# A change to a kernel

A Trainium2 kernel in raw Bass. Each change is traced through the code before it is run; then its result is given, and at the end why.

## The inputs

From the reference program:

~~~python
kernel_name = 'mk_sandwich_d1_jaxref_r2_320b6b'
_drawn_inputs = setup_inputs
def setup_inputs(seed: int=0):
    np.random.seed(seed)
    _w = jnp.asarray
    def _L0_attn_setup():
        import jax, jax.numpy as jnp
        import numpy as np
        D_MODEL = 512
        NUM_HEADS = 16
        HEAD_DIM = D_MODEL // NUM_HEADS
        ALPHA = 1.0
        key = jax.random.key(seed)
        ks = jax.random.split(key, 9)
        B, T, D = (2, 1024, D_MODEL)
        s = 1.0 / np.sqrt(D)
        inp = {'x': jax.random.normal(ks[0], (B, T, D), dtype=jnp.float32), 'Wq': jax.random.uniform(ks[1], (D, D), jnp.float32, -s, s), 'bq': jax.random.uniform(ks[2], (D,), jnp.float32, -s, s), 'Wk': jax.random.uniform(ks[3], (D, D), jnp.float32, -s, s), 'bk': jax.random.uniform(ks[4], (D,), jnp.float32, -s, s), 'Wv': jax.random.uniform(ks[5], (D, D), jnp.float32, -s, s), 'bv': jax.random.uniform(ks[6], (D,), jnp.float32, -s, s), 'Wo': jax.random.uniform(ks[7], (D, D), jnp.float32, -s, s), 'bo': jax.random.uniform(ks[8], (D,), jnp.float32, -s, s)}
        return inp
    _L0_attn_in = _L0_attn_setup()
    def _L0_ffn_setup():
        import jax, jax.numpy as jnp
        import numpy as np
        IN_FEATURES = 512
        ACT_BITS = 4
        def _hadamard(size: int) -> np.ndarray:
            h = np.array([[1.0]], dtype=np.float64)
            while h.shape[0] < size:
                h = np.block([[h, h], [h, -h]])
            return (h / np.sqrt(size)).astype(np.float32)
        def _quantize_activations(x, bits=ACT_BITS):
            pos = 2 ** (bits - 1) - 1
            neg = 2 ** (bits - 1)
            scale = jnp.clip(jnp.max(jnp.abs(jax.lax.stop_gradient(x)), axis=-1, keepdims=True), 1e-05) / pos
            q = jnp.clip(jnp.round(x / scale), -neg, pos) * scale
            return x + jax.lax.stop_gradient(q - x)
        def _ternary_quantize_ste(w):
            scale = jnp.clip(jnp.mean(jnp.abs(jax.lax.stop_gradient(w)), axis=1, keepdims=True), 1e-05)
            n = w / scale
            tern = jnp.where(n > 0.5, 1.0, jnp.where(n < -0.5, -1.0, 0.0))
            q = tern * scale
            return w + jax.lax.stop_gradient(q - w)
        key = jax.random.key(seed)
        k1, k2 = jax.random.split(key)
        x = jax.random.normal(k1, (8, 4096, IN_FEATURES), dtype=jnp.float32)
        bound = 1.0 / np.sqrt(IN_FEATURES)
        weight = jax.random.uniform(k2, (512, IN_FEATURES), dtype=jnp.float32, minval=-bound, maxval=bound)
        return {'x': x, 'weight': weight}
    _L0_ffn_in = _L0_ffn_setup()
    _d = {'L0_attn_x': _L0_attn_in['x'], 'L0_attn_Wq': _L0_attn_in['Wq'], 'L0_attn_bq': _L0_attn_in['bq'], 'L0_attn_Wk': _L0_attn_in['Wk'], 'L0_attn_bk': _L0_attn_in['bk'], 'L0_attn_Wv': _L0_attn_in['Wv'], 'L0_attn_bv': _L0_attn_in['bv'], 'L0_attn_Wo': _L0_attn_in['Wo'], 'L0_attn_bo': _L0_attn_in['bo'], 'L0_ffn_weight': _L0_ffn_in['weight']}
    _x0 = _d['L0_attn_x']
    _d['L0_attn_x'] = jax.random.normal(jax.random.fold_in(jax.random.key(seed), 1), (8, 1024, 512), dtype=_x0.dtype)
    del _x0
    return _d
def setup_inputs(seed=0):
    import zlib
    import numpy as np
    out = dict(_drawn_inputs(seed))
    spreads = {}
    factors = {}
    for name, (base, spread) in spreads.items():
        noise = np.random.default_rng([zlib.crc32(name.encode()), seed]).standard_normal(out[name].shape)
        drawn = base * np.exp(spread * noise) if base else spread * noise
        out[name] = jnp.asarray(drawn.astype(out[name].dtype))
    for name, factor in factors.items():
        out[name] = (out[name] * factor).astype(out[name].dtype)
    return out
~~~

## The kernel

This version passes the check below. Parts that the changes do not touch are left out, as marked.

~~~python
from contextlib import ExitStack
import concourse.bass as bass
from concourse import mybir
P = 128
B, T, D = 8, 1024, 512
NH, HD = 16, 32
TT = T // P
KC = D // P
HALF = T // 2
EPS = 1e-5
QMAX = 7.0
ROUND = 1.5 * 2.0 ** 23
SCALE = float(HD) ** -0.5
# ... lines 14 to 19 left out
RP = 3 * HD
SEG = 40
NSEG = (T - 1) // SEG
# ... lines 23 to 25 left out
TP = 2
# ... lines 27 to 29 left out
F16 = mybir.dt.float16
# ... lines 31 to 34 left out
def until(eng, sem, value):
    if not isinstance(value, int) or value > 0:
        eng.wait_ge(sem, value)
def fast_path(nc, x, wqT, wkT, wvT, woT, bq, bk, bv, bo, wff, had16, identity, window, ident16,
              rows_const, headsel, out, flag_sb):
    with ExitStack() as ctx:
        def sb(name, shape, dt):
            return ctx.enter_context(nc.sbuf_tensor("f_" + name, shape, dt))
        def sem(name):
            return ctx.enter_context(nc.semaphore("f_" + name))
# ... lines 45 to 47 left out
        ps_st = [ps("st0"), ps("st1")]
        ps_o = [ps("o0"), ps("o1")]
        ps_front = ps("front")
        ps_back = ps("back")
        W = {n: (sb(f"w{n}h", [P, KC, D], F16), sb(f"w{n}l", [P, KC, D], F16)) for n in "qkvo"}
        had = sb("had", [P, KC, D], F16)
# ... lines 54 to 64 stand in the diff
        identb = sb("identb", [P, P], BF16)
        window_sb = sb("window", [P, 2 * P], F32)
        sel = sb("sel", [P, 4, P], BF16)
        ones = sb("ones", [P, HD], F32)
        bo_bc = sb("bo_bc", [P, D], F32)
        ffscale_bc = sb("ffscale_bc", [P, D], F32)
        bias = sb("bias", [P, 3, KC], F32)
# ... lines 72 to 76 left out
        x2T = (sb("x2Th", [P, KC, TP * P], F16), sb("x2Tl", [P, KC, TP * P], F16))
# ... lines 78 to 81 left out
        mh = sb("mh", [P, 8 * TT], F16)
        mrow = sb("mrow", [8 * TT, P], F16)
# ... lines 84 to 112 left out
        front_turned = sem("front_turned")
        xTh_made = sem("xTh_made")
        xTl_made = sem("xTl_made")
        f_veps_made = sem("f_veps_made")
        f_rstd_made = sem("f_rstd_made")
        front_step = sem("front_step")
# ... lines 119 to 125 stand in the diff
        v_product = sem("v_product")
        v_kept = sem("v_kept")
        scored = sem("scored")
        max_found = sem("max_found")
        max_high = sem("max_high")
        min_found = sem("min_found")
# ... lines 132 to 175 left out
        wstage = [t[:].bitcast(F32).rearrange("p a n -> p (a n)").rearrange("p (c n) -> p c n", n=D)
                  for pair in xT for t in pair]
# ... lines 178 to 205 left out
        def _(sp):
            for i, src in enumerate((wqT, wkT, wvT, woT)):
                sp.dma_start(wstage[i], src.rearrange("(c p) n -> p c n", p=P)).then_inc(w_in, 16)
            sp.dma_start(ffstage, wff.rearrange("(c p) n -> p c n", p=P)).then_inc(w_in, 16)
            with nc.allow_non_contiguous_dma(reason="bias columns of 2 KiB"):
                for i, src in enumerate((bq, bk, bv)):
                    sp.dma_start(bias[:, i, :], src.rearrange("(c p) -> p c", p=P)).then_inc(w_in, 16)
# ... lines 213 to 216 left out
            sp.dma_start(window_sb[:], window).then_inc(consts_in, 16)
            sp.dma_start(sel[:], headsel).then_inc(consts_in, 16)
            for i in range(2):
                sp.dma_start(Qs[i][RP:P], rows_const[0]).then_inc(consts_in, 16)
                sp.dma_start(Ks[i][RP:P], rows_const[1]).then_inc(consts_in, 16)
            def load_front(fb, g):
# ... lines 223 to 237 stand in the diff
                    sp.dma_start(
                        Qs[g % 2][RP + part:RP + part + 1, :, :].rearrange("q r (i l) -> q (r i) l", l=P),
                        mrow[part * 4 * TT:(part + 1) * 4 * TT, :]).then_inc(max_in, 16)
            def step(b, par, g, att, front, back, ahead):
                if back:
                    sp.wait_ge(x1_made, (b - 1) * TT + (TP * g + BP))
# ... lines 244 to 246 left out
                if att:
                    max_rows(b * 4 + g, g)
                if ahead:
# ... lines 250 to 255 left out
        def _(pool):
# ... lines 257 to 264 left out
            def power(dst, src, made, value, done):
                pool.wait_ge(made, value)
                nc.gpsimd.tensor_tensor(dst, src, minus_half[:], ALU.pow).then_inc(done, 1)
            def clear_future(s, p):
                pool.wait_ge(expd, s * 16 + (4 * p + 4))
                pool.sem_inc(pool_waited, 1)
                d = PT[p % 2][:].rearrange("p r (a c) -> p r a c", c=P)[:, :, 1::2, :]
                nc.gpsimd.affine_select(out=d, in_=d, compare_op=ALU.is_ge, fill=0.0, base=0,
                                        pattern=[[0, 4], [0, 2], [1, P]],
                                        channel_multiplier=-1).then_inc(masked, 1)
            def square_of(s, i):
# ... lines 276 to 282 stand in the diff
                kb = (b - 1) * 4 + g
                k = (b - 1) * TT + TP * g
                if front:
                    power(f_rstd, f_veps, f_veps_made, b * 4 + (g + 5), f_rstd_made)
                if ahead:
                    square_of(s + 1, 0)
                    square_of(s + 1, 1)
                if back:
                    power(y_rstd, y_veps, y_veps_made, kb + (1 + BP), y_rstd_made)
                if att:
                    clear_future(s, 0)
                if back:
                    power(x_rstd, x_veps, x_veps_made, kb + (1 + BP), x_rstd_made)
                if ahead:
                    square_of(s + 1, 2)
                if att:
                    clear_future(s, 1)
                if ahead:
                    square_of(s + 1, 3)
                if att:
                    clear_future(s, 2)
                    clear_future(s, 3)
                if back:
                    power(z_rstd, z_veps, z_veps_made, kb + (1 + BP), z_rstd_made)
                    for t in range(TP):
                        pool.wait_ge(z_normed, k + (t + 1 + BP))
                        nc.gpsimd.tensor_tensor(z[:, t, :], z[:, t, :], x1[:, t, :],
                                                ALU.add).then_inc(out_made, 1)
# ... lines 311 to 322 left out
        def _(act):
            act.wait_ge(w_in, 16 * WLOADS)
            nc.scalar.activation(identb[:], ident[:], ACT.Copy).then_inc(setup_act, 1)
            for i, n in enumerate("qkvo"):
# ... lines 327 to 340 left out
            def front_high(n, g, par, t):
                act.wait_ge(front_turned, n + (t + 1))
                col0 = (TP * g + t) * P
                nc.scalar.activation(xT[par][0][:, :, col0:col0 + P],
                                     ps_front[:].rearrange("p (c n) -> p c n", c=KC), ACT.Copy,
                                     scale=SX).then_inc(xTh_made, 1)
# ... lines 347 to 355 stand in the diff
                until(act, pv_done, s * 4 - 4)
                nc.scalar.activation(V[g % 2][:, 4 * half:4 * half + 4, :],
                                     ps_front[:].rearrange("p (t n) -> p t n", n=P), ACT.Copy,
                                     scale=1.0 / SQ).then_inc(v_kept, 1)
            def keep_max(s):
                act.wait_ge(max_turned, s + 1)
                until(act, max_in, s * 32)
                nc.scalar.activation(mrow[:], ps_s[0][0:8 * TT, 0:P // 2].bitcast(F16),
                                     ACT.Copy).then_inc(max_kept, 1)
            def exps(s, p, half):
                lo = 0 if p else P
                for r in (2 * half, 2 * half + 1):
                    act.wait_ge(keyed, s * 16 + (4 * p + r + 1))
                    if r == 0:
                        until(act, pv_done, s * 4 + (p - 1))
                    nc.scalar.activation(PT[p % 2][:, r, lo:D], ps_st[r % 2][:, lo:D], ACT.Exp,
                                         scale=1.0 / SS).then_inc(expd, 1)
            def heads_high(s, g, par, p):
                act.wait_ge(o32_made, s * 4 + (p + 1))
                nc.scalar.activation(OT[par][0][:, g, 2 * p * P:2 * (p + 1) * P], o32[:, p % 2, :],
                                     ACT.Identity, bias=bias[:, 2, g:g + 1]).then_inc(OTh_made, 1)
# ... lines 377 to 382 left out
            def round_levels(k, t):
                act.wait_ge(qinv_made, k + (t + 1 + BP))
                nc.scalar.activation(y[:, t, :], ps_back[:], ACT.Identity, bias=round_col[:],
# ... lines 386 to 392 left out
            def step(b, par, g, att, front, back, ahead):
# ... lines 394 to 397 left out
                apar, ag = ahead_of(par, g)
                if ahead:
                    qk_high_part(s + 1, ag, 0)
                if att:
                    keep_max(s)
                if ahead:
                    qk_high_part(s + 1, ag, 1)
                if front and g == 3:
                    front_high(n, g, 1 - par, 0)
                if att:
                    exps(s, 0, 0)
                if front and g == 3:
                    front_high(n, g, 1 - par, 1)
                if att:
                    exps(s, 0, 1)
                if ahead:
                    qk_high_part(s + 1, ag, 2)
                if att:
                    exps(s, 1, 0)
                if ahead:
                    qk_high_part(s + 1, ag, 3)
                if att:
                    exps(s, 1, 1)
# ... lines 421 to 423 left out
                if att:
                    exps(s, 2, 0)
                if back:
# ... lines 427 to 429 left out
                if att:
                    exps(s, 2, 1)
                    heads_high(s, g, par, 1)
                if back:
                    x2_high(k, 1)
                if ahead:
                    keep_v(s + 1, ag, 0)
                if att:
                    exps(s, 3, 0)
                if back:
# ... lines 440 to 450 stand in the diff
                if back:
                    keep_q(k, 1)
                if ahead:
                    keep_v(s + 1, ag, 1)
                if back:
                    for t in range(TP):
                        act.wait_ge(z_cols, kb + (1 + BP))
                        nc.scalar.activation(z[:, t, :], z[:, t, :], ACT.Identity, bias=z_off[:, t:t + 1],
# ... lines 459 to 468 left out
        def _(dve):
# ... lines 470 to 478 left out
            for i, n in enumerate("qkvo"):
# ... lines 480 to 482 left out
                setup(nc.vector.scalar_tensor_tensor(W[n][1][:], wstage[i], WSCALE[n], W[n][0][:],
                                                     ALU.mult, ALU.subtract))
            setup(nc.vector.tensor_reduce(guard[:, 4:5], bias[:], AX_XY, ALU.max, apply_absolute_value=True))
# ... lines 486 to 488 left out
            setup(nc.vector.tensor_scalar(bias[:, 0, :], bias[:, 0, :], SQ * SCALE, None, ALU.mult))
            setup(nc.vector.tensor_scalar(bias[:, 1:3, :], bias[:, 1:3, :], SQ, None, ALU.mult))
# ... lines 491 to 494 left out
            for c in range(KC):
                setup(nc.vector.tensor_scalar(fftmp[:, c, :], ffstage[:, c, :], ffcol[:, 3, c:c + 1], None,
                                              ALU.is_lt))
                setup(nc.vector.scalar_tensor_tensor(fftern[:, c, :], ffstage[:, c, :], ffcol[:, 2, c:c + 1],
                                                     fftmp[:, c, :], ALU.is_gt, ALU.subtract))
# ... lines 500 to 509 left out
            def front_stats(fs):
# ... lines 511 to 513 left out
                until(dve, xn_made, fs * 2)
# ... lines 515 to 519 left out
                nc.vector.tensor_scalar(f_veps, f_mv[:, :, 1], EPS, None, ALU.add).then_inc(f_veps_made, 1)
            def front_norm(fs, n):
                dve.wait_ge(f_rstd_made, fs + 1)
                for t in range(TP):
                    nc.vector.tensor_scalar(xin[:, t, :], xin[:, t, :], f_mv[:, t, 0:1], f_rstd[:, t:t + 1],
                                            ALU.subtract, ALU.mult).then_inc(xn_made, 1)
            def front_low(n, g, par, t):
                dve.wait_ge(xTh_made, n + (t + 1))
                cols = slice((TP * g + t) * P, (TP * g + t + 1) * P)
                nc.vector.scalar_tensor_tensor(xT[par][1][:, :, cols],
                                               ps_front[:].rearrange("p (c n) -> p c n", c=KC), SX,
                                               xT[par][0][:, :, cols], ALU.mult, ALU.subtract)\
                  .then_inc(xTl_made, 1)
            def qk_low_part(s, g, i):
# ... lines 534 to 542 stand in the diff
                dst = nmax[:, s:s + 1] if isinstance(s, int) else nmax[:, bass.ds(s, 1)]
                nc.vector.tensor_reduce(dst, ps_front[:], AX_X, ALU.max).then_inc(norms_kept, 1)
            def maxima(s, g, p, half):
                for r in (2 * half, 2 * half + 1):
                    c = 4 * p + r
                    dve.wait_ge(scored, s * 16 + (c + 1))
                    if c == 0:
                        until(dve, max_parts, s - 1)
                    take_wait()
                    for j in range(2):
                        I = 2 * p + j
                        lo = 0 if I else P
                        sc = ps_s[r % 2][:, j * 2 * P + lo:(j + 1) * 2 * P]
                        nc.vector.tensor_tensor_reduce(
                            out=sc, in0=sc, in1=window_sb[:, lo:2 * P], scale=1.0, scalar=LOW, op0=ALU.add,
                            op1=ALU.max, accum_out=rmax[:, g % 2, r * TT + I:r * TT + I + 1])\
                          .then_inc(max_found, 1)
            def split_max(s, g):
                dve.wait_ge(max_found, (s + 1) * 32)
                dst = mmin[:, s:s + 1] if isinstance(s, int) else mmin[:, bass.ds(s, 1)]
                nc.vector.tensor_reduce(dst, rmax[:, g % 2, :], AX_X, ALU.min).then_inc(min_found, 1)
                until(dve, max_turned, s)
# ... lines 565 to 567 left out
                nc.vector.scalar_tensor_tensor(mh[:, 4 * TT:8 * TT], rmax[:, g % 2, :], -1.0 / SQ,
                                               mh[:, 0:4 * TT], ALU.mult, ALU.subtract)\
                  .then_inc(max_parts, 1)
            def normalise(s, p):
                dve.wait_ge(pv_done, s * 4 + (p + 1))
                until(dve, OTl_made, s * 4 + (p - 1))
# ... lines 574 to 577 left out
            def heads_low(s, g, par, p):
                cols = slice(2 * p * P, 2 * (p + 1) * P)
                dve.wait_ge(OTh_made, s * 4 + (p + 1))
                nc.vector.scalar_tensor_tensor(OT[par][1][:, g, cols], o32[:, p % 2, :], bias[:, 2, g:g + 1],
                                               OT[par][0][:, g, cols], ALU.add, ALU.subtract)\
                  .then_inc(OTl_made, 1)
            def step(b, par, g, att, front, back, ahead):
# ... lines 585 to 588 left out
                apar, ag = ahead_of(par, g)
# ... lines 590 to 595 left out
                def statistics(which, src, mv):
                    for t in range(TP):
                        note(nc.vector.bn_stats(bst[:, which, t, :], src[:, t, :]))
                    settled()
                    take_wait()
                    for t in range(TP):
                        note(nc.vector.bn_aggr(mv[:, t, :], bst[:, which, t, :]))
                    settled()
                def find_scale(t):
                    a, q, i = amax[:, t:t + 1], qscale[:, t:t + 1], qinv[:, t:t + 1]
                    dve.wait_ge(h_product, k + (t + 1 + BP))
                    note(nc.vector.tensor_reduce(a, ps_back[:], AX_X, ALU.max, apply_absolute_value=True))
                    settled()
                    note(nc.vector.tensor_scalar(a, a, HAD / SX, 1e-5, ALU.mult, ALU.max))
                    settled()
                    note(nc.vector.tensor_scalar(q, a, 1.0 / QMAX, None, ALU.mult))
                    settled()
                    note(nc.vector.reciprocal(i, q))
                    settled()
                    nc.vector.tensor_scalar(i, i, HAD / SX, None, ALU.mult).then_inc(qinv_made, 1)
                def level(t):
                    dve.wait_ge(rounded, k + (t + 1 + BP))
                    dve.wait_ge(h_product, k + (TP + BP))
                    nc.vector.tensor_scalar(q16[:, t, :], y[:, t, :], ROUND, QMAX, ALU.subtract,
                                            ALU.min).then_inc(q_made, 1)
                def y_out(t):
                    dve.wait_ge(y_product, k + (t + 1 + BP))
                    nc.vector.scalar_tensor_tensor(y[:, t, :], ps_back[:], 1.0 / (SQ * SW), bo_bc[:],
                                                   ALU.mult, ALU.add).then_inc(y_made, 1)
                def residual():
# ... lines 626 to 628 left out
                    for t in range(TP):
                        nc.vector.scalar_tensor_tensor(x1[:, t, :], y[:, t, :], y_rstd[:, t:t + 1],
                                                       xres[:, t, :], ALU.mult, ALU.add).then_inc(x1_made, 1)
# ... lines 632 to 635 left out
                    nc.vector.tensor_scalar(x_veps, x_mv[:, :, 1], EPS, None, ALU.add)\
                      .then_inc(x_veps_made, 1)
                def x2_norm():
                    dve.wait_ge(x_rstd_made, kb + (1 + BP))
                    for t in range(TP):
                        nc.vector.tensor_scalar(y[:, t, :], x1[:, t, :], x_mv[:, t, 0:1], x_rstd[:, t:t + 1],
                                                ALU.subtract, ALU.mult).then_inc(x2_made, 1)
                def x2_low(t):
                    dve.wait_ge(x2h_made, k + (t + 1 + BP))
                    nc.vector.scalar_tensor_tensor(x2T[1][:, :, t * P:(t + 1) * P],
                                                   ps_back[:].rearrange("p (c n) -> p c n", c=KC), SX,
                                                   x2T[0][:, :, t * P:(t + 1) * P], ALU.mult,
                                                   ALU.subtract).then_inc(x2l_made, 1)
                def scale_out(t):
                    dve.wait_ge(f_product, k + (t + 1 + BP))
                    if t == 0:
                        dve.wait_ge(out_done, kb * 16 + 16)
                    nc.vector.tensor_tensor(z[:, t, :], ps_back[:], ffscale_bc[:], ALU.mult)\
                      .then_inc(z_made, 1)
                if front:
                    front_stats(b * 4 + (g + 4))
                if ahead:
                    qk_low_part(s + 1, ag, 0)
                if back:
# ... lines 660 to 662 left out
                if ahead:
                    qk_low_part(s + 1, ag, 1)
                if back:
# ... lines 666 to 668 left out
                    nc.vector.tensor_scalar(y_veps, y_mv[:, :, 1], EPS, None, ALU.add)\
# ... lines 670 to 673 left out
                if back:
                    residual()
                if ahead:
                    qk_low_part(s + 1, ag, 2)
                if back:
                    x2_norm()
                if ahead:
# ... lines 681 to 694 stand in the diff
                    heads_low(s, g, par, 1)
# ... lines 696 to 734 stand in the diff
                    dve.wait_ge(z_made, k + (TP + BP))
                    statistics(2, z, z_mv)
                    note(nc.vector.tensor_tensor(z_veps, z_mv[:, :, 1], qscale2, ALU.mult))
                    settled()
                    nc.vector.tensor_scalar(z_veps, z_veps, EPS, None, ALU.add).then_inc(z_veps_made, 1)
                    dve.wait_ge(z_rstd_made, kb + (1 + BP))
# ... lines 741 to 744 left out
                    nc.vector.tensor_tensor(z_off, y_off, z_off, ALU.subtract).then_inc(z_cols, 1)
# ... lines 746 to 753 left out
            keep_norms(0)
            for p in range(4):
                for half in range(2):
                    maxima(0, 0, p, half)
# ... lines 758 to 765 left out
            for i in range(2):
                rows = slice(i * 64, (i + 1) * 64)
# ... lines 768 to 780 left out
            judged(nc.vector.tensor_scalar(flag_sb[:], g1[:, 0:1], -1.0, 1.0, ALU.mult, ALU.add))
        @block.tensor
        def _(pe):
# ... lines 784 to 801 left out
            def turn_front(n, t, free):
                free(t)
                pe.wait_ge(xn_made, n + (t + 1))
                for c in range(KC):
                    mm = pe.transpose(ps_front[:, c * P:(c + 1) * P], xin[:, t, c * P:(c + 1) * P], ident[:])
                mm.then_inc(front_turned, 1)
            def split_product(dst, lhs, rhs):
                n = 0
                for c in range(KC):
                    for a, b in ((0, 0), (1, 0), (0, 1)):
                        mm = pe.matmul(dst, lhs[a](c), rhs[b](c), start=(n == 0), stop=(n == 3 * KC - 1))
                        n += 1
                return mm
            def qk(s, par, g, i, ready):
# ... lines 816 to 818 left out
                if i == 0:
                    until(pe, v_kept, s * 2)
                else:
                    pe.wait_ge(qk_low, s * 4 + i)
                w = W["qk"[m]]
                split_product(ps_front[:],
                              [lambda c, h=h: w[h][:, c, g * P:(g + 1) * P] for h in range(2)],
                              [lambda c, h=h: xT[par][h][:, c, half * HALF:(half + 1) * HALF]
                               for h in range(2)]).then_inc(qk_product, 1)
            def values(s, par, g, half, turned):
                if half == 0:
                    pe.wait_ge(qk_low, s * 4 + 4)
# ... lines 831 to 833 left out
                for t in range(4):
                    tile = slice((4 * half + t) * P, (4 * half + t + 1) * P)
                    mm = split_product(ps_front[:, t * P:(t + 1) * P],
                                       [lambda c, h=h: xT[par][h][:, c, tile] for h in range(2)],
                                       [lambda c, h=h: W["v"][h][:, c, g * P:(g + 1) * P] for h in range(2)])
                mm.then_inc(v_product, 1)
            def norms(s):
                pe.wait_ge(v_kept, s * 2 + 1)
                pe.wait_ge(squared, s * 4 + 4)
                for i in range(4):
# ... lines 844 to 851 stand in the diff
                    for j in range(2):
                        I = 2 * p + j
                        lo = 0 if I else P
                        mm = pe.matmul(ps_s[r % 2][:, j * 2 * P + lo:(j + 1) * 2 * P],
                                       Qs[g % 2][0:RP, r, I * P:(I + 1) * P],
                                       Ks[g % 2][0:RP, r, (I - 1) * P + lo:(I + 1) * P], start=True, stop=True)
                    mm.then_inc(scored, 1)
            def turn_max(s):
                pe.wait_ge(max_parts, s + 1)
                pe.sem_inc(pe_waited, 1)
                pe.transpose(ps_s[0][0:8 * TT, 0:P // 2].bitcast(F16), mh[:], identh[:]).then_inc(max_turned, 1)
# ... lines 863 to 865 left out
            def keys(s, g, p, half):
                if p == 0 and half == 0:
                    pe.wait_ge(max_in, (s + 1) * 32)
                for r in (2 * half, 2 * half + 1):
                    until(pe, expd, s * 16 + (4 * p + r - 1))
                    for J, I, at, w in parts(p):
                        mm = pe.matmul(ps_st[r % 2][:, at:at + w], Ks[g % 2][:, r, J * P:(J + 1) * P],
                                       Qs[g % 2][:, r, I * P:I * P + w], start=True, stop=True)
                    mm.then_inc(keyed, 1)
            def weigh(s, g, p):
                pe.wait_ge(masked, s * 4 + (p + 1))
                until(pe, o32_made, s * 4 + (p - 1))
                if p == 0:
                    pe.wait_ge(v_kept, s * 2 + 2)
                blocks = parts(p)
                for n, (J, I, at, w) in enumerate(blocks):
                    o = (I - 2 * p) * P
                    for summing in range(2):
                        for r in range(4):
                            rows = slice(r * HD, (r + 1) * HD)
                            mm = pe.matmul(ps_o[p % 2][rows, summing * 2 * P + o:summing * 2 * P + o + w],
                                           ones[:] if summing else V[g % 2][:, J, rows],
                                           PT[p % 2][:, r, at:at + w], start=(n == 0 and not summing),
                                           stop=(n == len(blocks) - 1 and summing == 1),
                                           skip_group_check=True)
                mm.then_inc(pv_done, 1)
            def step(b, par, g, att, front, back, ahead):
# ... lines 893 to 895 left out
                apar, ag = ahead_of(par, g)
# ... lines 897 to 899 left out
                def front_tile(t):
                    if t == 0:
                        turn_front(n, t, lambda t: pe.wait_ge(qk_low, s * 4 + (8 if g < 3 else 6)))
# ... lines 903 to 906 left out
                def out_product(t):
# ... lines 908 to 910 left out
                    tile = slice((TP * g + t) * P, (TP * g + t + 1) * P)
# ... lines 912 to 928 left out
                def turn_q(t):
                    back_bank(*((rounded, 2) if t == 0 else (qT_made, 1)))
                    pe.wait_ge(q_made, k + (t + 1 + BP))
                    for c in range(KC):
                        mm = pe.transpose(ps_back[:, 0:D // 2].bitcast(BF16)[:, c * P:(c + 1) * P],
                                          q16[:, t, c * P:(c + 1) * P], identb[:])
                    mm.then_inc(q_turned, 1)
                def second(t):
                    back_bank(*((qT_made, 2) if t == 0 else (z_made, 1)))
                    for c in range(KC):
                        mm = pe.matmul(ps_back[:], qT[:, c, t * P:(t + 1) * P], ternT[:, c, :],
                                       start=(c == 0), stop=(c == KC - 1))
                    mm.then_inc(f_product, 1)
                if ahead:
                    qk(s + 1, apar, ag, 0, ready)
                if back:
                    out_product(0)
                if att:
                    turn_max(s)
                if ahead:
                    qk(s + 1, apar, ag, 1, ready)
                if back:
# ... lines 951 to 953 left out
                if att:
# ... lines 955 to 957 left out
                if att:
                    keys(s, g, 0, 1)
                if ahead:
                    qk(s + 1, apar, ag, 2, ready)
                if att:
                    keys(s, g, 1, 0)
                if ahead:
                    qk(s + 1, apar, ag, 3, ready)
# ... lines 966 to 979 stand in the diff
                    keys(s, g, 2, 1)
# ... lines 981 to 1020 stand in the diff
                    values(s + 1, apar, ag, 1, 0)
            for g in range(4):
                for t in range(TP):
                    turn_front(TP * g, t, lambda t: until(pe, xTl_made, TP * g + t))
            for i in range(4):
# ... lines 1026 to 1029 left out
            for p in range(4):
                for half in range(2):
                    scores(0, 0, p, half)
            run_steps(pe, step)
def halves(lo, hi):
    return [(a, b) for a, b in ((lo, min(hi, HALF)), (max(lo, HALF), hi)) if a < b]
def general_path(nc, x, wqT, wkT, wvT, woT, bq, bk, bv, bo, wff, hadamard, identity, decay, maskT, rank3, out):
    with ExitStack() as ctx:
        def sb(name, shape, dt):
            return ctx.enter_context(nc.sbuf_tensor("g_" + name, shape, dt))
        def sem(name):
            return ctx.enter_context(nc.semaphore("g_" + name))
        bank = ctx.enter_context(nc.psum_tensor("g_bank", [P, 2 * T], F32))
        headout = ctx.enter_context(nc.psum_tensor("g_headout", [P, T], F32))
        sums = ctx.enter_context(nc.psum_tensor("g_sums", [P, T], F32))
# ... lines 1045 to 1049 left out
        decay_sb = sb("decay", [P, T], F32)
        maskT_sb = sb("maskT", [P, P], F32)
        key_rows = sb("key_rows", [P, T], F32)
        query_rows = sb("query_rows", [P, T], F32)
# ... lines 1054 to 1062 left out
        Y = sb("Y", [P, TT, D], F32)
        xT = sb("xT", [P, KC, T], F32)
        QT = sb("QT", [P, KC, T], F32)
        KT = sb("KT", [P, KC, T], F32)
        V = sb("V", [P, TT, D], F32)
        OT = sb("OT", [P, KC, T], F32)
        PT = sb("PT", [P, 2, T], F32)
        recip = sb("recip", [P, T], F32)
        norm = sb("norm", [P, 2, D], F32)
        q16 = V[:, 0:TT // 2, :].bitcast(BF16).rearrange("p a n -> p (a n)").rearrange("p (t n) -> p t n", n=D)
        qT = OT[:, 0:KC // 2, :].bitcast(BF16).rearrange("p a n -> p (a n)").rearrange("p (c n) -> p c n", n=T)
# ... lines 1074 to 1123 left out
        for n, (name, _) in enumerate(jobs):
# ... lines 1125 to 1132 left out
        def _(sp):
# ... lines 1134 to 1142 left out
            with nc.allow_non_contiguous_dma(reason="two bias columns of 2 KiB"):
# ... lines 1144 to 1170 left out
        def _(act):
# ... lines 1172 to 1188 left out
            with act.Fori(0, B) as b:
                def keep(n, dst, src, func=ACT.Copy, **kw):
                    act.wait_ge(filled, b * JOBS + (n + 1))
                    nc.scalar.activation(dst, src, func, **kw).then_inc(act_kept, 1)
# ... lines 1193 to 1195 left out
                for m in range(2):
                    for c in range(KC):
                        for half in range(2):
                            n = first["qk"] + (m * KC + c) * 2 + half
                            keep(n, (QT, KT)[m][:, c, half * HALF:(half + 1) * HALF], slot(n), ACT.Identity,
                                 bias=(bqs[:, c:c + 1] if m == 0 else bqk[:, 1, c:c + 1]),
                                 scale=(SCALE if m == 0 else 1.0))
                for h in range(NH):
                    act.wait_ge(max_turned, b * NH + (h + 1))
                    r = h % 4
                    nc.scalar.activation(query_rows[r * HD:r * HD + 1, :], sums[0:1, :], ACT.Copy,
                                         scale=-1.0).then_inc(max_row, 1)
                    for J in range(TT):
# ... lines 1209 to 1214 left out
                        nc.scalar.activation(PT[:, J % 2, J * P:T], bank[:, (J % 2) * T + J * P:(J % 2 + 1) * T],
# ... lines 1216 to 1224 left out
        def _(dve):
# ... lines 1226 to 1236 left out
            for c in range(KC):
                link(nc.vector.tensor_scalar(V[:, c, :], Y[:, c, :], ffcol[:, 3, c:c + 1], None, ALU.is_lt))
                link(nc.vector.scalar_tensor_tensor(tern[:, c, :], Y[:, c, :], ffcol[:, 2, c:c + 1], V[:, c, :],
                                                    ALU.is_gt, ALU.subtract))
# ... lines 1241 to 1245 left out
            with dve.Fori(0, B) as b:
# ... lines 1247 to 1263 left out
                def rstd_of(n):
                    nc.vector.tensor_scalar(veps[:], mv[:, :, 1], EPS, None, ALU.add).then_inc(veps_done, 1)
                    dve.wait_ge(rstd_done, b * 4 + n)
                def turn_in(stage, base):
                    for t in range(TT):
                        if t >= 2:
                            dve.wait_ge(filled, b * JOBS + (first[stage] + t - 1))
                        nc.vector.tensor_scalar(norm[:, t % 2, :], X[:, t, :], mv[:, t, 0:1], rstd[:, t:t + 1],
                                                ALU.subtract, ALU.mult).then_inc(normed, 1)
# ... lines 1273 to 1276 left out
                for t in range(TT):
                    n = first["v"] + t
                    dve.wait_ge(filled, b * JOBS + (n + 1))
                    nc.vector.tensor_tensor(V[:, t, :], slot(n), bv_bc[:], ALU.add).then_inc(dve_kept, 1)
                for h in range(NH):
                    g, r = divmod(h, 4)
                    rows = slice(r * HD, (r + 1) * HD)
                    for I in range(TT):
                        n = h * TT + I
                        W = (I + 1) * P
                        s = bank[:, (I % 2) * T:(I % 2) * T + W]
# ... lines 1288 to 1290 left out
                        dst = Y[:, 2 * (I % 4):2 * (I % 4) + 2, :].rearrange("p a n -> p (a n)")[:, 0:W]
# ... lines 1292 to 1296 left out
                        nc.vector.tensor_tensor_reduce(out=dst, in0=s, in1=decay_sb[:, T - W:T], scale=1.0,
                                                       scalar=LOW, op0=ALU.add, op1=ALU.max,
# ... lines 1299 to 1305 left out
                for t in range(TT):
                    n = first["y"] + t
                    dve.wait_ge(filled, b * JOBS + (n + 1))
                    nc.vector.tensor_tensor(Y[:, t, :], slot(n), bo_bc[:], ALU.add).then_inc(dve_kept, 1)
# ... lines 1310 to 1312 left out
                for t in range(TT):
                    note(nc.vector.tensor_scalar(Y[:, t, :], Y[:, t, :], mv[:, t, 0:1], rstd[:, t:t + 1],
                                                 ALU.subtract, ALU.mult))
                settled()
                for t in range(TT):
                    note(nc.vector.tensor_tensor(X[:, t, :], X[:, t, :], Y[:, t, :], ALU.add))
# ... lines 1319 to 1322 left out
                for t in range(TT):
                    n = first["h"] + t
                    dve.wait_ge(filled, b * JOBS + (n + 1))
                    col = slice(t, t + 1)
# ... lines 1327 to 1337 left out
                    note(nc.vector.tensor_scalar(norm[:, t % 2, :], slot(n), qinv[:, col], ROUND,
                                                 ALU.mult, ALU.add))
                    settled()
                    nc.vector.tensor_scalar(q16[:, t, :], norm[:, t % 2, :], ROUND, QMAX,
                                            ALU.subtract, ALU.min).then_inc(dve_kept, 1)
# ... lines 1343 to 1355 left out
                for t in range(TT):
                    note(nc.vector.tensor_scalar(Y[:, t, :], Y[:, t, :], mv[:, t, 0:1], qinv[:, t:t + 1],
                                                 ALU.subtract, ALU.mult))
                settled()
                for t in range(TT):
                    nc.vector.tensor_tensor(Y[:, t, :], Y[:, t, :], X[:, t, :], ALU.add).then_inc(final, 1)
# ... lines 1362 to 1364 left out
        def _(pe):
# ... lines 1366 to 1382 left out
            with pe.Fori(0, B) as b:
# ... lines 1384 to 1395 left out
                def turn(stage, done, per, src, depth, idn, view):
                    for t in range(TT):
                        n = first[stage] + t
# ... lines 1399 to 1407 left out
                for m in range(2):
                    for c in range(KC):
                        for half in range(2):
                            product(first["qk"] + (m * KC + c) * 2 + half,
                                    lambda k: w_sb["qk"[m]][:, k, c * P:(c + 1) * P],
                                    lambda k: xT[:, k, half * HALF:(half + 1) * HALF])
# ... lines 1414 to 1418 left out
                for h in range(NH):
                    g, r = divmod(h, 4)
                    rows = slice(r * HD, (r + 1) * HD)
                    for I in range(TT):
# ... lines 1423 to 1427 left out
                        for lo, hi in halves(0, (I + 1) * P):
                            mm = pe.matmul(bank[:, (I % 2) * T + lo:(I % 2) * T + hi],
# ... lines 1430 to 1439 left out
                    def weigh(J):
                        n = h * TT + J
                        pe.wait_ge(expd, b * NH * TT + (n + 1))
                        for lo, hi in halves(J * P, T):
                            pe.matmul(headout[rows, lo:hi], V[:, J, h * HD:(h + 1) * HD], PT[:, J % 2, lo:hi],
                                      start=(J == 0), stop=(J == TT - 1), skip_group_check=True)
                            mm = pe.matmul(sums[rows, lo:hi], ones[:, 0:HD], PT[:, J % 2, lo:hi],
                                           start=(J == 0), stop=(J == TT - 1), skip_group_check=True)
                        mm.then_inc(pv_done, 1)
                    for J in range(TT):
# ... lines 1450 to 1452 left out
                        for lo, hi in halves(J * P, T):
                            dst = bank[:, (J % 2) * T + lo:(J % 2) * T + hi]
# ... lines 1455 to 1548 left out
~~~

## The check

Each version is built for the chip and then run in the instruction-level simulator with its race detector on. The run must end, and the outputs must be finite and agree with the reference within bounds. A version can fail by a data race, a semaphore race, a deadlock, NaN or inf, wrong values, a read of memory that it has not written, or a refusal by the build. The simulator fills memory that was never written with NaN and refuses most reads of bytes that still belong to an earlier tile.

## Change 1, to the kernel above

~~~diff
--- before.py
+++ after.py
@@ -54,11 +54,11 @@
         ternT = sb("ternT", [P, KC, D], BF16)
         xT = [(sb(f"xTh{i}", [P, KC, T], F16), sb(f"xTl{i}", [P, KC, T], F16)) for i in range(2)]
         OT = [(sb(f"OTh{i}", [P, KC, T], F16), sb(f"OTl{i}", [P, KC, T], F16)) for i in range(2)]
-        Qs = [sb(f"Qs{i}", [P, 4, T], F16) for i in range(2)]
-        Ks = [sb(f"Ks{i}", [P, 4, T], F16) for i in range(2)]
+        stacks = [sb(f"stacks{i}", [P, 2, 4, T], F16) for i in range(2)]
+        Qs, Ks = ([t[:, m] for t in stacks] for m in range(2))
         V = [sb(f"V{i}", [P, TT, P], F32) for i in range(2)]
         PT = [sb(f"PT{i}", [P, 4, D], F32) for i in range(2)]
-        stage = sb("stage", [P, 2, 2, T], F16)
+        stage = sb("stage", [P, 4, T], F16)
         square = sb("square", [P, 4, HALF], BF16)
         ident = sb("ident", [P, P], F32)
         identh = sb("identh", [P, P], F16)
@@ -119,7 +119,7 @@
         qk_product = sem("qk_product")
         qk_high = sem("qk_high")
         qk_low = sem("qk_low")
-        stacked = sem("stacked")
+        stacked = [sem("stacked0"), sem("stacked1")]
         squared = sem("squared")
         norms_product = sem("norms_product")
         norms_kept = sem("norms_kept")
@@ -223,15 +223,16 @@
                 until(sp, front_turned, fb * TT + TP * g)
                 sp.dma_start(xin[:], rows_of(x, fb, g)).then_inc(xin_in, 16)
             def restack(s, g):
-                for m in range(2):
-                    until(sp, qk_low, s * 4 + (m + 3))
-                    if m == 0:
+                for half in range(2):
+                    until(sp, qk_low, s * 4 + 2 * (half + 1))
+                    if half == 0:
                         until(sp, keyed, s * 16 - 16)
-                    dst, order = ((Qs, (0, 0, 1)), (Ks, (0, 1, 0)))[m]
-                    for part, which in enumerate(order):
+                    cols = slice(half * HALF, (half + 1) * HALF)
+                    for part, which in enumerate(((0, 2), (0, 3), (1, 2))):
+                        pair = slice(which[0], which[1] + 1, which[1] - which[0])
                         for r in range(4):
-                            sp.dma_start(dst[g % 2][part * HD:(part + 1) * HD, r, :],
-                                         stage[r * HD:(r + 1) * HD, m, which, :]).then_inc(stacked, 16)
+                            sp.dma_start(stacks[g % 2][part * HD:(part + 1) * HD, :, r, cols],
+                                         stage[r * HD:(r + 1) * HD, pair, cols]).then_inc(stacked[half], 16)
             def max_rows(s, g):
                 until(sp, max_kept, s + 1)
                 for part in range(2):
@@ -276,7 +277,7 @@
                 pool.wait_ge(qk_high, s * 4 + (i + 1))
                 until(pool, norms_product, s)
                 half, m = divmod(i, 2)
-                h = stage[:, m, 0, half * HALF:(half + 1) * HALF]
+                h = stage[:, 2 * m, half * HALF:(half + 1) * HALF]
                 nc.gpsimd.tensor_tensor(square[:, 2 * m + half, :], h, h, ALU.mult).then_inc(squared, 1)
             def step(b, par, g, att, front, back, ahead):
                 s = b * 4 + g
@@ -347,9 +348,9 @@
             def qk_high_part(s, g, i):
                 half, m = divmod(i, 2)
                 act.wait_ge(qk_product, s * 4 + (i + 1))
-                until(act, stacked, s * (16 * 24))
+                until(act, stacked[half], s * (16 * 12))
                 until(act, squared, s * 4)
-                nc.scalar.activation(stage[:, m, 0, half * HALF:(half + 1) * HALF], ps_front[:], ACT.Identity,
+                nc.scalar.activation(stage[:, 2 * m, half * HALF:(half + 1) * HALF], ps_front[:], ACT.Identity,
                                      bias=bias[:, m, g:g + 1]).then_inc(qk_high, 1)
             def keep_v(s, g, half):
                 act.wait_ge(v_product, s * 2 + (half + 1))
@@ -440,11 +441,9 @@
                     round_levels(k, 0)
                 if att:
                     heads_high(s, g, par, 2)
+                    exps(s, 3, 1)
                 if back:
                     round_levels(k, 1)
-                if att:
-                    exps(s, 3, 1)
-                if back:
                     keep_q(k, 0)
                 if att:
                     heads_high(s, g, par, 3)
@@ -534,9 +533,9 @@
                 half, m = divmod(i, 2)
                 cols = slice(half * HALF, (half + 1) * HALF)
                 dve.wait_ge(qk_high, s * 4 + (i + 1))
-                until(dve, stacked, s * (16 * 24))
-                nc.vector.scalar_tensor_tensor(stage[:, m, 1, cols], ps_front[:], bias[:, m, g:g + 1],
-                                               stage[:, m, 0, cols], ALU.add, ALU.subtract)\
+                until(dve, stacked[half], s * (16 * 12))
+                nc.vector.scalar_tensor_tensor(stage[:, 2 * m + 1, cols], ps_front[:], bias[:, m, g:g + 1],
+                                               stage[:, 2 * m, cols], ALU.add, ALU.subtract)\
                   .then_inc(qk_low, 1)
             def keep_norms(s):
                 dve.wait_ge(norms_product, s + 1)
@@ -681,14 +680,20 @@
                     qk_low_part(s + 1, ag, 3)
                 if att:
                     normalise(s, 0)
+                if ahead:
+                    maxima(s + 1, ag, 0, 0)
+                if att:
+                    heads_low(s, g, par, 0)
                 if front and g < 3:
                     front_low(n, g, 1 - par, 0)
-                if att:
-                    heads_low(s, g, par, 0)
+                if ahead:
+                    maxima(s + 1, ag, 0, 1)
                 if back:
                     x2_low(0)
                 if att:
                     normalise(s, 1)
+                if ahead:
+                    maxima(s + 1, ag, 1, 0)
                 if front and g < 3:
                     front_low(n, g, 1 - par, 1)
                 if att:
@@ -696,39 +701,36 @@
                 if back:
                     x2_low(1)
                 if ahead:
-                    maxima(s + 1, ag, 0, 0)
-                    maxima(s + 1, ag, 0, 1)
+                    maxima(s + 1, ag, 1, 1)
                 if back:
                     find_scale(0)
+                if ahead:
+                    maxima(s + 1, ag, 2, 0)
                 if att:
                     normalise(s, 2)
-                if ahead:
-                    maxima(s + 1, ag, 1, 0)
+                if back:
+                    find_scale(1)
+                if ahead:
+                    maxima(s + 1, ag, 2, 1)
                 if att:
                     heads_low(s, g, par, 2)
                 if back:
-                    find_scale(1)
-                if ahead:
-                    maxima(s + 1, ag, 1, 1)
-                if back:
                     level(0)
+                if ahead:
+                    maxima(s + 1, ag, 3, 0)
+                if back:
                     level(1)
-                if ahead:
-                    keep_norms(s + 1)
-                    maxima(s + 1, ag, 2, 0)
                 if att:
                     normalise(s, 3)
-                if ahead:
-                    maxima(s + 1, ag, 2, 1)
-                if att:
-                    heads_low(s, g, par, 3)
-                if ahead:
-                    maxima(s + 1, ag, 3, 0)
-                if back:
-                    scale_out(0)
                 if ahead:
                     maxima(s + 1, ag, 3, 1)
                     split_max(s + 1, ag)
+                if att:
+                    heads_low(s, g, par, 3)
+                if back:
+                    scale_out(0)
+                if ahead:
+                    keep_norms(s + 1)
                 if back:
                     scale_out(1)
                     note(nc.vector.tensor_tensor(qscale2, qscale, qscale, ALU.mult))
@@ -844,8 +846,9 @@
                     mm = pe.matmul(ps_front[:], sel[:, i, :], square[:, i, :], start=(i == 0), stop=(i == 3))
                 mm.then_inc(norms_product, 1)
             def scores(s, g, p, half):
+                if p % 2 == 0 and half == 0:
+                    pe.wait_ge(stacked[p // 2], (s + 1) * (16 * 12))
                 if p == 0 and half == 0:
-                    pe.wait_ge(stacked, (s + 1) * (16 * 24))
                     until(pe, max_kept, s)
                 for r in (2 * half, 2 * half + 1):
                     until(pe, max_found, s * 32 + (2 * (4 * p + r) - 2))
@@ -966,14 +969,20 @@
                 if att:
                     keys(s, g, 1, 1)
                     weigh(s, g, 0)
+                if ahead:
+                    scores(s + 1, ag, 0, 0)
                 if front and g < 3:
                     front_tile(0)
                 if att:
                     keys(s, g, 2, 0)
+                if ahead:
+                    scores(s + 1, ag, 0, 1)
                 if back:
                     turn_x2(0)
                 if att:
                     weigh(s, g, 1)
+                if ahead:
+                    scores(s + 1, ag, 1, 0)
                 if front and g < 3:
                     front_tile(1)
                 if att:
@@ -981,40 +990,35 @@
                 if back:
                     turn_x2(1)
                 if ahead:
-                    scores(s + 1, ag, 0, 0)
+                    scores(s + 1, ag, 1, 1)
                     values(s + 1, apar, ag, 0, n + TP if front else every)
-                    scores(s + 1, ag, 0, 1)
                 if att:
                     keys(s, g, 3, 0)
                 if back:
                     transform(0)
                 if ahead:
-                    scores(s + 1, ag, 1, 0)
+                    scores(s + 1, ag, 2, 0)
                 if att:
                     weigh(s, g, 2)
-                if ahead:
-                    scores(s + 1, ag, 1, 1)
                 if back:
                     transform(1)
+                if ahead:
+                    scores(s + 1, ag, 2, 1)
                 if att:
                     keys(s, g, 3, 1)
                 if ahead:
+                    scores(s + 1, ag, 3, 0)
+                if back:
+                    turn_q(0)
+                if att:
+                    weigh(s, g, 3)
+                if ahead:
+                    scores(s + 1, ag, 3, 1)
+                if back:
+                    turn_q(1)
+                    second(0)
+                if ahead:
                     norms(s + 1)
-                    scores(s + 1, ag, 2, 0)
-                if back:
-                    turn_q(0)
-                if att:
-                    weigh(s, g, 3)
-                if ahead:
-                    scores(s + 1, ag, 2, 1)
-                if back:
-                    turn_q(1)
-                if ahead:
-                    scores(s + 1, ag, 3, 0)
-                if back:
-                    second(0)
-                if ahead:
-                    scores(s + 1, ag, 3, 1)
                 if back:
                     second(1)
                 if ahead:
~~~

### Trace

1. The hunks in order.
- Allocation: `Qs`/`Ks` become views of `stacks[i]`, [P,2,4,T]. `stage` becomes [P,4,T].
- `stacked` becomes two semaphores.
- `restack`: loops over column halves, with 12 DMAs per half.
- `square_of`, `qk_high_part`, `qk_low_part`: index 2m or 2m+1, and per-half `stacked` waits.
- ACT step: `exps(s, 3, 1)` moves ahead of `round_levels(k, 1)`.
- DVE step: `maxima` starts earlier, `keep_norms` moves later, and `heads_low`/`scale_out` shift.
- `scores`: waits on a half's semaphore at p=0 and p=2.
- PE step: `scores` starts before `front_tile(0)`, and `norms` follows `second(0)`.

2. Do the new names cover the old bytes? Old `Qs[i]`+`Ks[i]` is 8T F16 per partition, and `stacks[i]` is also 8T. `stage` was 2·2·T and is 4T. The generator yields two lists, m=0 then m=1, so `Qs[i] = stacks[i][:, 0]` and `Ks[i] = stacks[i][:, 1]`, each [P,4,T]. Within a view r steps T and a column steps 1, so `"q r (i l) -> q (r i) l"` in `max_rows` still merges. Rows RP:P are filled by `rows_const` through the same names. Space does not grow.

3. Does the restack move the right pieces? Stage rows are 0=Qh, 1=Ql, 2=Kh, 3=Kl. Old Q order (0,0,1) means Qh,Qh,Ql; old K order (0,1,0) means Kh,Kl,Kh. New pairs: (0,2) gives slice(0,3,2) → Qh,Kh. (0,3) gives slice(0,4,3) → Qh,Kl. (1,2) gives slice(1,3,1) → Ql,Kh. All three parts match. Source and destination are both [32,2,512], with the partition in dim 0 and a contiguous last dim, which satisfies the Trainium skill's page on DMA about SBUF-side patterns.

4. Semaphore counts: 3 parts × 4 r = 12 DMAs of 16, so 192 per half per s, matching `16 * 12`. Can a later s help fill an earlier wait? Half 0 of s+1 waits `qk_low`, produced after ACT and DVE passed `stacked[0] >= (s+1)*192`. So all twelve of s have landed first. The two halves may be in flight together, but each counts on its own semaphore. The skill's DMA page warns about in-flight DMAs sharing one semaphore; here only the full total of a batch is awaited, so no partial count is used.

5. Can `stage` be overwritten while a DMA reads it? i=0,1 write half 0 and i=2,3 write half 1, since `half, m = divmod(i, 2)`. Half 0 DMAs start at `qk_low >= 4s+2`, when Q and K of half 0 are both complete, and read only `cols` of half 0. ACT writing half 1 at that time touches other bytes. At s+1, half h is rewritten only after `stacked[h] >= (s+1)*192`, and after `squared` for Pool's read. That question is settled.

6. Can `scores` read columns not yet stacked? p=0: Q columns 0–255, K columns 0–255. p=1: Q 256–511, K 128–511. All lie in half 0, covered by `stacked[0]`. p=2: Q 512–767, K 384–767, after `stacked[1] >= (s+1)*192`. p=3 follows on the same queue, and `keys` comes a step later. Overwriting: `restack(s)` waits `keyed >= 16s-16`, so `keys(s-2)`, the last reader of that buffer, has finished; for half 1 the same earlier wait on SP holds.

7. Does starting `scores(s+1)` early collide in PSUM? `ps_s[0]` is also the target of `turn_max(s)`. `until(pe, max_kept, s)` in `scores(s+1)` demands s+1, so `keep_max(s)` has read it. Each chunk c waits `max_found >= 32s+2c-2`, meaning chunk c-2, the earlier user of that bank, is done. `rmax` uses g%2, and `maxima` at c=0 waits `max_parts`. Closed for the first, middle and last chunks.

8. Deadlock, first stretch of a full step. S(0,0) needs the half 0 restack, which needs `qk_low` parts 0 and 1, long before. SP reaches it after `max_rows(s)`, which needs `turn_max` and `keep_max`, both earlier. The body under SP's `if ahead:` is left out, so the position of `load_front` relative to `restack` is not visible. DVE `normalise(s,0)` needs `weigh(0)`, ahead of S(0,0). S(0,1) needs M(0,0), which follows only `normalise(0)`. M(0,1) sits after `heads_low(0)` and `front_low(0)`; the latter needs `front_tile(0)`, ahead of S(0,1). S(1,0) needs M(0,1). M(1,0) sits after `x2_low(0)` and `normalise(1)`, needing `turn_x2(0)` and `weigh(1)`, both ahead of S(1,0).

9. Middle stretch: S(1,1) needs M(1,0), passed. M(1,1) follows `front_low(1)`, `heads_low(1)`, `x2_low(1)`; these need `front_tile(1)`, `keys(2,1)` through ACT, and `turn_x2(1)`, all ahead of S(1,1). `values(0)` then needs the low front parts. S(2,0) needs M(1,1). M(2,0) follows `find_scale(0)`, served by `transform(0)` ahead of S(2,0). `normalise(2)` needs `weigh(2)`; `find_scale(1)` needs `transform(1)`; both precede S(2,1), which itself needs only M(2,0).

10. Last stretch: S(3,0) needs M(2,1), behind `find_scale(1)`, satisfied. `heads_low(2)` needs ACT's `heads_high(2)`, ahead of the moved `exps(3,1)`. `exps(3,1)` needs `keys(3,1)`, before S(3,0). `turn_q(0)` needs `rounded` 2 and `level(0)`; `round_levels(1)` follows `exps(3,1)`, so both arrive. `weigh(3)` needs `exps(3,1)` through Pool. S(3,1) needs M(3,0), which precedes `level(1)` and `normalise(3)`. `turn_q(1)` needs `keep_q(0)` and `level(1)`. `second(0)` needs `keep_q(1)`, behind `heads_high(3)` and `normalise(3)`: all available. DVE then runs M(3,1), `scale_out(0)`, `keep_norms`, `scale_out(1)`, while PE runs `second(0)`, `norms`, `second(1)`: consistent. No cycle appears.

11. `ps_front` sequence for g < 3: qk 3, front tiles, `values` 0, `norms`, `values` 1, as before. `norms` waits `v_kept >= 2s+1` (for its own s). `keep_norms` still precedes `scale_out(1)` and the end of the step. The `take_wait` body is left out; every `maxima` call still occurs once per half.

12. Forecast: the riskiest new access is `scores(s+1, ag, 2, 0)` reading half 1 of `stacks`, closed by `pe.wait_ge(stacked[p // 2], (s + 1) * (16 * 12))`. The remaining risk is the left-out SP body and `take_wait`. Pieces, counts, bank turns and engine orders agree, so a pass is expected.

Verdict before the run: it passes the check (chance of passing: 83 in 100).

### Result

The version passed the check.

## Why change 1 passed

A near version failed with a semaphore race:

~~~text
SemaphoreRace: PE (I-8592) waits for semaphore $117 f_stacked >= 192, which can be met by SP (I-78) (incremented it to 16), SP (I-79) (incremented it to 32), SP (I-80) (incremented it to 48), SP (I-81) (incremented it to 64), SP (I-82) (incremented it to 80), SP (I-83) (incremented it to 96), SP (I-84) (incremented it to 112), SP (I-85) (incremented it to 128), SP (I-86) (incremented it to 144), SP (I-87) (incremented it to 160), SP (I-88) (incremented it to 176), SP (I-89) (incremented it to 192) and also by SP (I-91) (incremented it to 208), SP (I-92) (incremented it to 224), SP (I-93) (incremented it to 240), SP (I-94) (incremented it to 256), SP (I-95) (incremented it to 272), SP (I-96)  [cut]
~~~

From that version to this one:

~~~diff
--- before.py
+++ after.py
@@ -120,5 +120,5 @@
         qk_high = sem("qk_high")
         qk_low = sem("qk_low")
-        stacked = sem("stacked")
+        stacked = [sem("stacked0"), sem("stacked1")]
         squared = sem("squared")
         norms_product = sem("norms_product")
@@ -233,5 +233,5 @@
                         for r in range(4):
                             sp.dma_start(stacks[g % 2][part * HD:(part + 1) * HD, :, r, cols],
-                                         stage[r * HD:(r + 1) * HD, pair, cols]).then_inc(stacked, 16)
+                                         stage[r * HD:(r + 1) * HD, pair, cols]).then_inc(stacked[half], 16)
             def max_rows(s, g):
                 until(sp, max_kept, s + 1)
@@ -349,5 +349,5 @@
                 half, m = divmod(i, 2)
                 act.wait_ge(qk_product, s * 4 + (i + 1))
-                until(act, stacked, s * (16 * 24))
+                until(act, stacked[half], s * (16 * 12))
                 until(act, squared, s * 4)
                 nc.scalar.activation(stage[:, 2 * m, half * HALF:(half + 1) * HALF], ps_front[:], ACT.Identity,
@@ -534,5 +534,5 @@
                 cols = slice(half * HALF, (half + 1) * HALF)
                 dve.wait_ge(qk_high, s * 4 + (i + 1))
-                until(dve, stacked, s * (16 * 24))
+                until(dve, stacked[half], s * (16 * 12))
                 nc.vector.scalar_tensor_tensor(stage[:, 2 * m + 1, cols], ps_front[:], bias[:, m, g:g + 1],
                                                stage[:, 2 * m, cols], ALU.add, ALU.subtract)\
@@ -848,5 +848,5 @@
             def scores(s, g, p, half):
                 if p % 2 == 0 and half == 0:
-                    pe.wait_ge(stacked, s * (16 * 24) + (p // 2 + 1) * (16 * 12))
+                    pe.wait_ge(stacked[p // 2], (s + 1) * (16 * 12))
                 if p == 0 and half == 0:
                     until(pe, max_kept, s)
~~~

The easiest place to break is PE's start on half 0 of the stacks while half 1 is still being copied. `restack` issues 3 × 4 = 12 DMAs per half, 192 increments, and nothing makes half 1's batch wait for half 0's copies to land: between them SP waits only on `qk_low`. With `.then_inc(stacked[half], 16)` and `pe.wait_ge(stacked[p // 2], (s + 1) * (16 * 12))`, only half 0's DMAs can meet the wait for half 0.

The near version kept one `stacked`. Its message shows PE waiting for `f_stacked >= 192`, met by I-78 to I-89 (16 up to 192) and also by I-91 onward (208 and up). The second group is likely half 1's batch. The rule behind the message is that a wait must not be reachable by increments that it did not count, unless these are ordered after the wait or after the increments that it counted. The Trainium skill's DMA page gives the chip reason: early completions of a later DMA can fill a shared count before the earlier data has landed.

Across steps the count stays exclusive. Half h of stage s+1 is rewritten only after `until(act, stacked[half], s * (16 * 12))` and its DVE twin, called with s+1. So all twelve DMAs of step s have landed before step s+1's batch can start.

The trace in hindsight. The forecast was right. Step 4 decided it: 12 × 16 = 192 per half, separate semaphores, only full totals awaited; step 6 ties p = 0 and 1 to half 0 and p = 2 and 3 to half 1.

Step 8 is false where it says M(0,0) "follows only `normalise(0)`". On DVE it also follows `residual()`, `x2_norm()` and `qk_low_part(s + 1, ag, 3)`, among others; the order argument survives.

The deadlock steps lean on left-out lines: SP's `if ahead:` body, `take_wait`, and ACT's stretch before `exps(s, 2, 0)`. The pass settles those doubts for the simulator, not for the chip, which was not run.

To carry over. When a batch of DMAs is split so that a reader can start after its first part, check whether the later part can be in flight at the same time; if so, a threshold on one shared semaphore does not identify the first part: give each part its own count, or order the later part's increments after the wait or after the increments that it counted.
